# A change to a kernel

A Trainium2 kernel in raw Bass. Each change is traced through the code before it is run; then its result is given, and at the end why.

## The inputs

From the reference program:

~~~python
kernel_name = 'mk_decoder_postln_d2_seqx_r4_91c077'
~~~

The reference program's inputs, by name, type and shape:

~~~text
x: float32 [8, 256, 512]
ctx_2048: float32 [8, 256, 512]
mask_BxSxS2_ff0: float32 [8, 256, 256]
L0_attn_Wq: float32 [512, 2048]
L0_attn_Wk: float32 [512, 1024]
L0_attn_Wv: float32 [512, 1024]
L0_attn_Wg: float32 [512, 8]
L0_attn_Wc: float32 [2048, 512]
L0_attn_bc: float32 [512]
L0_ffn_w_router: float32 [512, 128]
L0_ffn_w_gate: float32 [512, 2048]
L0_ffn_w_up: float32 [512, 2048]
L0_ffn_w_down: float32 [256, 512]
L0_ffn_amplitudes: float32 [128, 8, 2]
L0_ffn_expert_scale: float32 [128]
L0_ffn_shared_w_gate: float32 [512, 512]
L0_ffn_shared_w_up: float32 [512, 512]
L0_ffn_shared_w_down: float32 [512, 512]
L1_attn_Wq: float32 [512, 512]
L1_attn_Wk: float32 [128, 512]
L1_attn_Wv: float32 [128, 512]
L1_attn_memory: float32 [128, 128]
L1_attn_memory_norm: float32 [128, 1]
L1_attn_memory_weight: float32 [1]
L1_xattn_wq: float32 [512, 512]
L1_xattn_bq: float32 [512]
L1_xattn_wk: float32 [512, 512]
L1_xattn_bk: float32 [512]
L1_xattn_wv: float32 [512, 512]
L1_xattn_bv: float32 [512]
L1_xattn_wo: float32 [512, 512]
L1_xattn_bo: float32 [512]
L1_ffn_router_w: float32 [8, 512]
L1_ffn_down_w: float32 [8, 16, 512]
L1_ffn_up_w: float32 [8, 512, 16]
~~~

## The kernel

This version passes the check below. Parts that the changes do not touch are left out, as marked.

~~~python
from contextlib import ExitStack
import numpy as np
import concourse.bass as bass
from concourse import mybir
F32 = mybir.dt.float32
F32R = mybir.dt.float32r
BF16 = mybir.dt.bfloat16
I32 = mybir.dt.int32
ALU = mybir.AluOpType
ACTF = mybir.ActivationFunctionType
AX = mybir.AxisListType
NT = 16
# ... lines 13 to 18 left out
        self.sem, self.base, self.by = sem, base, by
# ... lines 20 to 47 left out
class Kit:
# ... lines 49 to 65 left out
    def flag(self, name, n, by=1):
        f = Flag(self.sem(name), self.told.get(name, 0), by)
# ... lines 68 to 113 left out
        self.K, self.tiles, self.by_act, self.after = K, list(tiles), by_act, after
# ... lines 115 to 233 left out
    before = [0] + [NT + 8 * k for k in range(6)]
# ... lines 235 to 1073 left out
def experts0(K, apart):
# ... lines 1075 to 1108 left out
        base, q = 80 * (p // 2), p % 2
# ... lines 1110 to 1148 left out
    def banks():
        for tick in range(first, last):
# ... lines 1151 to 1153 left out
            if tick < 159:
                for v in out_at.get(tick, ()):
                    R.use(("e_out", v), 1, o_add.upto(v + 1), among=among)
            for v in flip_at.get(tick, ()):
                R.use(("e_flip", v), 1, u_lo.upto(v + 1), among=among)
            if tick >= 159:
                for v in out_at.get(tick, ()):
# ... lines 1161 to 1174 left out
    def tensor(e):
# ... lines 1176 to 1264 left out
        for tick in range(first, last):
# ... lines 1266 to 1270 left out
            if tick < 159:
                for v in out_at.get(tick, ()):
                    out(v)
            for v in flip_at.get(tick, ()):
                flip(v)
            if tick >= 159:
                for v in out_at.get(tick, ()):
# ... lines 1278 to 1289 left out
    def scalar(e):
        for tick in range(first, last):
# ... lines 1292 to 1319 left out
            for v in flip_at.get(tick, ()):
# ... lines 1321 to 1354 left out
    def vector(e):
# ... lines 1356 to 1404 left out
        def add_out(tick):
            for v in out_at.get(tick, ()):
# ... lines 1407 to 1411 left out
        for tick in range(first, last):
# ... lines 1413 to 1423 left out
            for v in flip_at.get(tick, ()):
# ... lines 1425 to 1489 left out
                last_.then_inc(w_lo.sem, 1)
            if tick in down_at:
                k, c = down_at[tick], (2, 4, 0)[down_at[tick]]
                e.wait_ge(*d_hi.upto(k + 1))
                for a in (0, 1):
                    last_ = e.tensor_tensor(DL[:, c + a, :], dst[:, a, :], DH[:, c + a, :].bitcast(F32), ALU.subtract)
                last_.then_inc(d_lo.sem, 1)
            yield
    def sync(e):
        def fetch(w):
            k = w % 10
            if k < 2:
                for a, name in enumerate(("sgate", "sup")):
                    e.dma_start(sg[:, :, 256 * a:256 * a + 256], d[name][:, :, 256 * k:256 * k + 256]).then_inc(in_w.sem, 16)
            else:
                e.dma_start(sg[:, :, :], d["gu"][k - 2]).then_inc(in_w.sem, 16)
        def down(k):
            c = (2, 4, 0)[k]
            e.dma_start(dst[:, :, :], d["wd"][:, c:c + 2, :]).then_inc(in_d.sem, 16)
        for tick in range(first, last):
            if tick == first:
                for x in second_half:
                    e.wait_ge(*x)
                e.dma_start(dst[:, :, :].rearrange("p a c -> p (a c)")[:, 0:512].rearrange("p (k c) -> p k c", k=KC),
                            d["wr"]).then_inc(in_r.sem, 16)
                fetch(0)
            if tick == -4:
                e.wait_ge(*r_hi.upto(1))
                e.wait_ge(*r_lo.upto(1))
                down(0)
                e.wait_ge(*w_lo.upto(1))
                fetch(1)
            if tick == -2:
                for x in old:
                    e.wait_ge(*x)
                e.dma_start(am[:, :, :], d["amp"]).then_inc(in_am.sem, 16)
                e.dma_start(es[:, :], d["es"].rearrange("(n a) -> n a", a=1)).then_inc(in_am.sem, 16)
            if tick in down_at and down_at[tick] < 2:
                e.wait_ge(*d_lo.upto(down_at[tick] + 1))
                down(down_at[tick] + 1)
            if tick >= 0 and tick in split_at and split_at[tick] < 19:
                e.wait_ge(*w_lo.upto(split_at[tick] + 1))
                fetch(split_at[tick] + 1)
            yield
    K.late, K.loadable, K.past_tiles, K.last_split = norms[2:], K.cross_ends, last, max(split_at) + 1
    K.early = (*K.cross_ends, w_lo.upto(20), d_lo.upto(3), r_mm.upto(4), t_mm.upto(152))
    K.ends = (o_mm.upto(48), u_hi.upto(48), o_add.upto(48), t_add.upto(112), w_lo.upto(20), d_lo.upto(3), t_mul.upto(U), *K.cross_ends)
    return Stage(last - first, banks, tensor, scalar, vector, gpsimd, sync)
def attention1(K):
    nc, d, PS, xN, idF = K.nc, K.d, K.PS, K.xN, K.idF
    J, B = 16, 8
    ends, came, late, loadable, early = K.ends, list(K.tx), K.late, K.loadable, K.early
    W = Places(K, 0)
    WH, WL = W("aWH", [128, KC, 768], F32R), W("aWL", [128, KC, 768], F32R)
    wst = K.nc.alloc_sbuf_tensor_at("awst", [128, KC, 768], F32, offset=W.at)
    XH, XL = [], []
    for i in range(2):
        XH.append(W(f"aXH{i}", [128, KC, 256], F32R))
        XL.append(W(f"aXL{i}", [128, KC, 256], F32R))
    QH = [W(f"aQH{i}", [128, 2, 256], F32R) for i in range(2)]
    QL = [W(f"aQL{i}", [128, 2, 256], F32R) for i in range(2)]
    KH, KL, vT = W("aKH", [128, 256], F32R), W("aKL", [128, 256], F32R), W("avT", [128, 256])
    qr = [W(f"aqr{i}", [128, 2, 256]) for i in range(2)]
    e1, sgm = [W("ae0", [128, 2, 256])], [W("sgm0", [128, 2, 256])]
    qs, ks = [W("aqs0", [128, 4, 2, 256], F32R)], [W("aks0", [128, 4, 256], F32R)]
    V = [W("aV0", [128, 2, 8, 32])]
    mw, w1, w0 = W("amw", [128, 1]), W("aw1", [128, 1]), W("aw0", [128, 1])
    mem = W("mem", [128, 130])
    M = [W(f"aM{i}", [128, 2, 16]) for i in range(2)]
    rc, rm = W("arc", [128, 2, 16, 1]), W("arm", [128, 2, 2, 1])
    assert W.at <= K.floor + 44160 + 32768
    qs += [W(f"aqs{i}", [128, 4, 2, 256], F32R) for i in (1, 2, 3)]
    e1.append(W("ae1", [128, 2, 256]))
    sgm.append(W("sgm1", [128, 2, 256]))
    PT = W("aPT", [128, 8, 2, 512])
    ks += [W(f"aks{i}", [128, 4, 256], F32R) for i in (1, 2)]
    V += [W(f"aV{i}", [128, 2, 8, 32]) for i in (1, 2)]
    nT = W("anT", [128, 2, 512])
    mh, ml = W("amh", [16, 256], F32R), W("aml", [16, 256], F32R)
    oN, am = W("aoN", [128, 2, 2, 8, 16]), W("aam", [128, 2, 2, 128])
# ... lines 1570 to 1581 stand in the diff
        put(base - 4, 4, "rows", j)
        for g in (0, 1):
            put(base + 4 * g + 5, 3, "pv", j, g)
        for lag, what in ((11, "fin"), (14, "n1"), (15, "n2"), (16, "n3"), (17, "n4")):
            put(base + lag, 7, what, j)
    put(-27, 7, "gate", 0)
    for i in range(10):
        put(8 * J - 28 + 2 * i, 8, "next_load", 0, i)
    for i in (0, 1):
        put(8 * J - 14 + 4 * i, 8, "next_split", 0, i)
    for p in (0, 1):
        for i in range(4):
            if p:
                put(10 + i, 7, "late_tile", p, i)
            put(5 + 12 * p + i, 7, "late_apply", p, i)
        put(3 + 12 * p, 7, "late_stats", p)
        put(4 + 12 * p, 7, "late_root", p)
    for n in range(11):
        put(-34 + n // 2, 5, "split", 0, n)
    first, alone, last = min(at), -17, max(at) + 1
    plan = [(slot, [what for _, _, what in sorted(at.get(slot, ()), key=lambda x: x[:2])]) for slot in range(first, last)]
    in_w, in_mem, in_mw = K.dma("dma_w"), K.dma("dma_mem", 3), K.dma("dma_mem_weight")
    in_k = [K.dma("dma_stack_k%d" % y, 6 * (3 - y // 2)) for y in range(3)]
    in_q = [K.dma("dma_stack_q%d" % z, 24) for z in range(4)]
    r_in = K.dma("dma_rows_in", 4 * J)
    w_hi, w_lo = K.flag("act_w_hi", 11), K.flag("pool_w_lo", 11)
    g_exp, g_out = K.flag("act_gate", 1), K.flag("dve_gates", 3)
    cleared, ones = K.flag("pool_cleared", 6), K.flag("pool_ones", 3)
    x_mm, x_hi, x_lo = K.flag("pe_turned", B), K.flag("act_x_hi", B), K.flag("dve_x_lo", B)
    k_mm, k_hi, k_lo = K.flag("pe_keys", B), K.flag("act_k_hi", B), K.flag("dve_k_lo", B)
    u_mm, v_in = K.flag("pe_project", B), K.flag("dve_values", B)
    v_mm, v_out = K.flag("pe_values", B), K.flag("act_values", B)
    q_mm, q_raw, q_hi, q_lo = (K.flag("pe_qk", 2 * J), K.flag("act_q", 2 * J), K.flag("act_q_hi", 2 * J),
                               K.flag("pool_q_lo", J))
    l_min, l_max, l_exp, l_out = K.flag("pool_min", J), K.flag("pool_max", J), K.flag("act_elu", J), K.flag("pool_elu", J)
    e_mm, e_out = K.flag("pe_memory", J), K.flag("dve_memory", J)
    s_mm, s_max = K.flag("pe_scores", 8 * J), K.flag("dve_max", 8 * J)
    m_mm, m_hi, m_lo = K.flag("pe_max_turned", J), K.flag("act_max_hi", J), K.flag("dve_max_lo", J)
    t_mm, t_exp = K.flag("pe_scores_turned", 8 * J), K.flag("act_exp", 8 * J)
    p_mm, p_out = K.flag("pe_attended", 2 * J), K.flag("act_attended", 2 * J)
    f_mm, f_out = K.flag("pe_fin", J), K.flag("dve_quotient", J)
    added = K.flag("pool_added", 4 * J)
    blocks = [(4, 0), (4, 1), (5, None)] + [(m, h) for m in range(4) for h in (0, 1)]
    nth, of_tile, n_added = {}, {}, 0
    R, rooms = K.rooms, K.rooms.of
    norms = {}
    for what, j, i in (step for _, slot in plan for step in slot):
        bt = j // 2
        if what in ("fin", "memory"):
            for q in (0, 1):
                n_added += 1
                nth[what, j, q] = n_added, of_tile.get(2 * bt + q)
                of_tile[2 * bt + q] = n_added
                K.tx[2 * bt + q] = (added.upto(n_added),)
        elif what == "n1" and j % 2 and j < 15:
            norms[j] = Norm(K, (j - 1, j), False)
    norms[15] = Norm(K, (14, 15), True)
    def banks():
        for _, slot in plan:
            for what, j, i in slot:
                bt = j // 2
                if what == "turn_hi":
                    R.take(("a_turn", bt), 2)
                elif what == "turn_lo":
                    R.give(("a_turn", bt), 2, x_lo.upto(bt + 1))
                elif what == "key":
                    R.use(("a_key", bt), 1, k_lo.upto(bt + 1))
                elif what == "value":
                    R.use(("a_value", bt), 1, v_in.upto(bt + 1))
                elif what == "query":
                    R.use(("a_query", j, i), 1, q_hi.upto(2 * j + i + 1))
                elif what == "value_turn":
                    R.use(("a_value_turn", bt), 1, v_out.upto(bt + 1))
                elif what == "scores":
                    R.use(("a_s", j, i), 2, s_max.upto(8 * j + i + 1))
                elif what == "rows":
                    R.use(("a_m", j), 1, m_lo.upto(j + 1), pack=True)
                elif what == "turned":
                    R.use(("a_t", j, i), 2, t_exp.upto(8 * j + i + 1))
                elif what == "pv":
                    R.use(("a_pv", j, i), 1, p_out.upto(2 * j + i + 1), pack=True)
                elif what in ("fin", "memory"):
# ... lines 1664 to 1673 left out
    def tensor(e):
# ... lines 1675 to 1680 left out
        for at_slot, slot in plan:
            if at_slot in (-28, alone):
                for w in early if at_slot == -28 else ends:
                    e.wait_ge(*w)
            for what, j, i in slot:
# ... lines 1686 to 1709 left out
                elif what == "query":
# ... lines 1711 to 1723 left out
                elif what == "memory":
# ... lines 1725 to 1791 left out
    def scalar(e):
        for w in loadable:
            e.wait_ge(*w)
        for at_slot, slot in plan:
            if at_slot in (-28, alone):
                for w in early if at_slot == -28 else ends:
                    e.wait_ge(*w)
            for what, j, i in slot:
# ... lines 1800 to 1820 left out
                elif what == "query":
# ... lines 1822 to 1866 left out
    def vector(e):
        step = K.steps(e, "dve_step")
        for at_slot, slot in plan:
            if at_slot in (-28, alone):
                for w in early if at_slot == -28 else ends:
                    e.wait_ge(*w)
            for what, j, i in slot:
# ... lines 1874 to 1881 left out
                elif what == "gate":
                    e.wait_ge(*g_exp.upto(1))
                    step(e.tensor_scalar(w1[:, :], w1[:, :], 1.0, None, ALU.add))
                    e.reciprocal(w1[:, :], w1[:, :]).then_inc(g_out.sem, 1)
                    e.wait_ge(*g_out.upto(1))
                    e.tensor_scalar(w0[:, :], w1[:, :], -1.0, 1.0, ALU.mult, ALU.add).then_inc(g_out.sem, 1)
                    e.wait_ge(*in_mem.upto(3))
                    e.tensor_scalar(mem[:, 0:128], mem[:, 0:128], w1[:, 0:1], None, ALU.mult).then_inc(g_out.sem, 1)
                elif what == "late_tile":
                    late[j].early(e, step, i, i + 1)
                elif what == "late_stats":
                    late[j].stats(e, step, 4)
                    late[j].seed(e, step)
                elif what == "late_root":
                    late[j].newton(e, step)
                    late[j].hand_over(e)
                elif what == "key":
                    b = rooms["a_key", bt][0]
                    if bt:
                        e.wait_ge(*in_k[(bt - 1) % 3].upto(6 * ((bt - 1) // 3 + 1)))
                    e.wait_ge(*k_hi.upto(bt + 1))
                    e.tensor_tensor(KL[:, :], PS[:, b, 0:256], KH[:, :].bitcast(F32), ALU.subtract).then_inc(k_lo.sem, 1)
                elif what == "value":
                    if bt:
                        e.wait_ge(*v_mm.upto(bt))
                    e.wait_ge(*u_mm.upto(bt + 1))
                    e.tensor_copy(vT[:, :], PS[:, rooms["a_value", bt][0], 0:256]).then_inc(v_in.sem, 1)
                elif what == "memory":
                    b = rooms["a_memory", j][0]
                    if j:
                        e.wait_ge(*added.upto(nth["memory", j - 1, 1][0]))
                    e.wait_ge(*e_mm.upto(j + 1))
                    v = PS[:, b:b + 2, :].rearrange("p q (a c) -> p q a c", a=2)
                    step(e.reciprocal(rm[:, :, :, :], v[:, :, :, 128:129]))
                    e.tensor_tensor(am[:, :, :, :], v[:, :, :, 0:128], rm[:, :, :, :].broadcast_to([128, 2, 2, 128]),
                                    ALU.mult).then_inc(e_out.sem, 1)
                elif what == "scores":
                    b = rooms["a_s", j, i][0]
                    if j >= 2 and i == 0:
                        e.wait_ge(*m_mm.upto(j - 1))
                    e.wait_ge(*s_mm.upto(8 * j + i + 1))
                    e.tensor_reduce(M[j % 2][:, :, :].rearrange("x q (h c) -> x h q c", h=2)[:, :, :, i],
                                    PS[:, b:b + 2, :].rearrange("p h (q k) -> p h q k", q=2), AX.X,
                                    ALU.max).then_inc(s_max.sem, 1)
                elif what == "rows":
                    b = rooms["a_m", j][0]
                    e.wait_ge(*m_hi.upto(j + 1))
                    if j:
                        e.wait_ge(*r_in.upto(4 * j))
                    e.scalar_tensor_tensor(out=ml[:, :], in0=PS[0:16, b, 0:256], scalar=-1.0, in1=mh[:, :].bitcast(F32),
                                           op0=ALU.mult, op1=ALU.subtract).then_inc(m_lo.sem, 1)
                elif what == "fin":
                    b = rooms["a_fin", j][0]
                    if j:
                        e.wait_ge(*added.upto(nth["fin", j - 1, 1][0]))
                    e.wait_ge(*f_mm.upto(j + 1))
                    v = PS[:, b:b + 2, :].rearrange("p q (h c) -> p q h c", c=32)
                    step(e.reciprocal(rc[:, :, :, :], v[:, :, :, 16:17]))
                    e.tensor_tensor(oN[:, :, :, :, :].rearrange("p q a h c -> p q (a h) c"), v[:, :, :, 0:16],
                                    rc[:, :, :, :].broadcast_to([128, 2, 16, 16]), ALU.mult).then_inc(f_out.sem, 1)
                elif j in norms and j < 15:
                    if what == "n1":
                        norms[j].stats(e, step)
                    elif what == "n2":
                        norms[j].seed(e, step)
                    elif what == "n3":
                        norms[j].newton(e, step)
                    elif what == "n4":
                        norms[j].apply_dve(e)
            yield
    def gpsimd(e):
        for w in loadable:
            e.wait_ge(*w)
        def clear(y):
            e.memset(ks[y][:, :, :].bitcast(F32), 1.0).then_inc(ones.sem, 1)
            e.memset(V[y][:, :, :, 16:32], 0.0).then_inc(cleared.sem, 1)
            e.wait_ge(*cleared.upto(2 * y + 1))
            e.memset(V[y][:, :, :, 16:17], 1.0).then_inc(cleared.sem, 1)
            e.wait_ge(*cleared.upto(2 * y + 2))
        for at_slot, slot in plan:
# ... lines 1962 to 1969 stand in the diff
                    m, h = blocks[i]
                    e.wait_ge(*w_hi.upto(i + 1))
                    e.tensor_tensor(part(WL, m, h), source(m, h), part(WH, m, h).bitcast(F32),
                                    ALU.subtract).then_inc(w_lo.sem, 1)
                elif what == "query" and i:
                    if j >= 2:
                        e.wait_ge(*in_q[(j - 2) % 4].upto(6 * ((j - 2) // 4 + 1)))
                    e.wait_ge(*q_raw.upto(2 * j + 2))
                    e.wait_ge(*q_hi.upto(2 * j + 2))
                    e.tensor_tensor(QL[j % 2][:, :, :], qr[j % 2][:, :, :], QH[j % 2][:, :, :].bitcast(F32),
                                    ALU.subtract).then_inc(q_lo.sem, 1)
                    e.wait_ge(*q_lo.upto(j + 1))
                    e.tensor_scalar(e1[j % 2][:, :, :], qr[j % 2][:, :, :], 0.0, None, ALU.min).then_inc(l_min.sem, 1)
                    e.wait_ge(*l_min.upto(j + 1))
                    e.tensor_scalar(qr[j % 2][:, :, :], qr[j % 2][:, :, :], 0.0, -1.0, ALU.max, ALU.add).then_inc(l_max.sem, 1)
                elif what == "next_split":
                    if i == 0:
                        for w in (*(f.upto(24) for f in in_q), *(f.upto(6 * (3 - y // 2)) for y, f in enumerate(in_k)),
                                  l_out.upto(J), l_exp.upto(J), v_mm.upto(B)):
                            e.wait_ge(*w)
                    K.next_split(e, i)
                elif what == "elu":
                    if j >= 2:
                        e.wait_ge(*e_mm.upto(j - 1))
                    e.wait_ge(*l_max.upto(j + 1))
                    e.wait_ge(*l_exp.upto(j + 1))
                    e.tensor_tensor(sgm[j % 2][:, :, :], e1[j % 2][:, :, :], qr[j % 2][:, :, :], ALU.add).then_inc(l_out.sem, 1)
                elif what in ("memory", "fin"):
                    e.wait_ge(*(e_out if what == "memory" else f_out).upto(j + 1))
                    for q in (0, 1):
                        t, before = 2 * bt + q, nth[what, j, q][1]
                        c = slice(256 * mp, 256 * mp + 256)
                        src = (am[:, q, :, :].rearrange("p a c -> p (a c)") if what == "memory" else
                               oN[:, q, :, :, :].rearrange("p a h c -> p (a h c)"))
                        for w in came[t] if before is None else (added.upto(before),):
                            e.wait_ge(*w)
                        e.tensor_tensor(xN[:, t, c], src, xN[:, t, c], ALU.add).then_inc(added.sem, 1)
            yield
    def sync(e):
        for at_slot, slot in plan:
            if at_slot == first:
                for w in loadable:
                    e.wait_ge(*w)
                e.dma_start(wst[:, :, :], d["aw"]).then_inc(in_w.sem, 16)
            elif at_slot == -28:
                for w in early:
                    e.wait_ge(*w)
                e.dma_start(mw[:, :], d["memw"].rearrange("(a n) -> a n", a=1).broadcast_to([128, 1])).then_inc(in_mw.sem, 16)
                for h in (0, 1):
                    e.dma_start(mem[64 * h:64 * h + 64, 0:128],
                                d["mem"].rearrange("(p h r) c -> h r p c", h=2, r=16)[h]).then_inc(in_mem.sem, 16)
                e.dma_start(mem[:, 128:129], d["memn"].rearrange("(p h r) c -> h r p c", h=2, r=16),
                            allow_slow_non_contiguous=True).then_inc(in_mem.sem, 16)
            for what, j, i in slot:
                bt, z, y = j // 2, j % 4, (j // 2) % 3
                if what == "key":
                    e.wait_ge(*k_hi.upto(bt + 1))
                    e.wait_ge(*k_lo.upto(bt + 1))
                    if bt < 3:
                        e.wait_ge(*ones.upto(y + 1))
                    else:
                        e.wait_ge(*t_mm.upto(8 * (2 * bt - 4)))
                    for r, s in enumerate((KH, KL, KH)):
                        for h in (0, 1):
                            e.dma_start(ks[y][64 * h + 16 * r:64 * h + 16 * r + 16, :, :].bitcast(F32),
                                        s[64 * h:64 * h + 64, :].bitcast(F32)).then_inc(in_k[y].sem, 16)
                elif what == "query" and i:
                    if j >= 4:
                        e.wait_ge(*t_mm.upto(8 * (j - 3)))
                    elif j == 1:
                        for w in ends:
                            e.wait_ge(*w)
                    e.wait_ge(*q_hi.upto(2 * j + 2))
                    for r in (0, 1, 2):
                        if r == 2:
                            e.wait_ge(*q_lo.upto(j + 1))
                        for h in (0, 1):
                            e.dma_start(qs[z][64 * h + 16 * r:64 * h + 16 * r + 16, :, :, :].bitcast(F32),
                                        (QL if r == 2 else QH)[j % 2][64 * h:64 * h + 64, :, :].bitcast(F32)
                                        ).then_inc(in_q[z].sem, 16)
# ... lines 2050 to 2068 left out
def cross1(K):
# ... lines 2070 to 2117 left out
    def put(slot, order, what, j, i=0):
        at.setdefault(slot, []).append((order, len(at), (what, j, i)))
# ... lines 2120 to 2126 left out
    for i, what in enumerate(("late1", "late2", "late3", "late4")):
        put((2, 6, 10, 12)[i], 6, what, 0)
    for j in range(J):
        base = 8 * j
# ... lines 2131 to 2165 left out
        if j % 2:
            for i, what in zip({5: (24, 24, 25, 26), 7: (16, 16, 16, 16)}.get(j, (22, 23, 26, 29)), ("n1", "n2", "n3", "n4")):
# ... lines 2168 to 2170 left out
    plan = [(slot, [what for _, _, what in sorted(at.get(slot, ()), key=lambda x: x[:2])]) for slot in range(first, last)]
# ... lines 2172 to 2202 left out
    def banks():
        R = K.self_rooms
        for at_slot, slot in plan:
            if at_slot == alone:
# ... lines 2207 to 2263 left out
    def tensor(e):
        for at_slot, slot in plan:
            if at_slot == alone:
# ... lines 2267 to 2407 left out
    def scalar(e):
        for at_slot, slot in plan:
            if at_slot == alone:
# ... lines 2411 to 2489 left out
    def vector(e):
# ... lines 2491 to 2495 left out
        for at_slot, slot in plan:
            if at_slot == alone:
# ... lines 2498 to 2648 left out
    def gpsimd(e):
        step = K.steps(e, "pool_step")
        for at_slot, slot in plan:
            if at_slot == alone:
# ... lines 2653 to 2708 left out
    def sync(e):
        for at_slot, slot in plan:
            if at_slot == alone:
# ... lines 2712 to 3183 left out
~~~

## The check

Each version is built for the chip and then run in the instruction-level simulator with its race detector on. The run must end, and the outputs must be finite and agree with the reference within bounds. A version can fail by a data race, a semaphore race, a deadlock, NaN or inf, wrong values, a read of memory that it has not written, or a refusal by the build. The simulator fills memory that was never written with NaN and refuses most reads of bytes that still belong to an earlier tile.

## Change 1, to the kernel above

~~~diff
--- before.py
+++ after.py
@@ -1570,12 +1570,13 @@
     at = {}
     def put(slot, order, what, j, i=0):
         at.setdefault(slot, []).append((order, len(at), (what, j, i)))
+    behind_rows = {("memory", 0, 0): 9, ("memory", 1, 0): 9, ("query", 2, 1): 3}
     for j in range(J):
         base = 8 * j
         for lead, what, i in (((28, "turn_hi", 0), (27, "turn_lo", 0), (26, "key", 0), (25, "value", 0), (24, "query", 0),
                                (23, "value_turn", 0), (22, "query", 1), (20, "elu", 0), (11, "memory", 0)) if j % 2 == 0 else
                               ((28, "query", 0), (26, "query", 1), (24, "elu", 0), (18, "memory", 0))):
-            put(base - lead, 6, what, j, i)
+            put(base - lead + behind_rows.get((what, j, i), 0), 6, what, j, i)
         for u in range(8):
             put(base - 13 + u, 0, "scores", j, u)
             put(base + u, 1, "turned", j, u)
@@ -1962,8 +1963,8 @@
             if at_slot in (-28, alone):
                 for w in early if at_slot == -28 else ends:
                     e.wait_ge(*w)
-                for y in (0,) if at_slot == -28 else (1, 2):
-                    clear(y)
+            for y in {-28: (0,), -12: (1, 2)}.get(at_slot, ()):
+                clear(y)
             for what, j, i in slot:
                 bt, mp = j // 2, j % 2
                 if what == "split":
~~~

### Trace

1. Hunk 1 adds `behind_rows` and shifts three plan entries later: ("memory",0,0) and ("memory",1,0) by 9 slots, ("query",2,1) by 3. It touches the plan of every engine, PSUM rooms `a_memory` and `a_query`, and the flags q_*, l_*, e_*, added. Hunk 2 moves the `clear(1)`, `clear(2)` memsets on gpsimd from slot -17 to slot -12; buffers ks[1..2], V[1..2], flags ones and cleared.

2. Slots by hand, `put(base - lead + shift, 6, ...)`:
 - j=0, base 0: query 1 at -22, elu at -20, memory -11 → -2.
 - j=1, base 8: query 0 at -20, query 1 at -18, elu at -16, memory -10 → -1.
 - j=2, base 16: key -10, value -9, query 0 at -8, value_turn -7, query 1 -6 → -3, elu at -4, memory at 5.
 - j=3, base 24: query 0 at -4, query 1 at -2, elu at 0, memory at 6.
 - j=4, base 32: query 1 at 10, elu at 12.
 The memory order 0, 1, 2, 3 (-2, -1, 5, 6) is kept. For j=2 the elu slot, -4, now precedes query 1, at -3; no key ("elu",2,0) stands in `behind_rows`.

3. Does moving elu in front of its query matter on gpsimd? The elu branch runs
 `e.wait_ge(*l_max.upto(j + 1))`, for j=2 three increments of l_max. The printed increment of l_max is in the gpsimd branch `elif what == "query" and i:`, whose last line ends `.then_inc(l_max.sem, 1)`. The flag is declared `K.flag("pool_max", J)`, 16 in all, one per j.
 Count on gpsimd in plan order: query(0,1) at -22 makes 1; elu(0) at -20 needs 1; query(1,1) at -18 makes 2; elu(1) at -16 needs 2; elu(2) at -4 needs 3 and finds 2. The third increment is query(2,1) at -3, later in the same instruction stream. GpSimd is a strict FIFO and waits before it goes on, so nothing behind the wait can raise it.

4. Could another engine raise l_max? The name is pool_max, and its total J is used up by the sixteen gpsimd queries with i=1. The printed vector and sync code never increment it; parts of tensor and scalar are left out, but an extra increment there would exceed the declared J. Could sorting save it? `sorted(..., key=lambda x: x[:2])` works inside one slot only, and -4 and -3 are different slots. The stop stands.

5. The same elu also has `e.wait_ge(*e_mm.upto(j - 1))`, one memory matmul group, now traced at -2 on tensor. Tensor might run ahead to it; its waits are left out. This second wait is not needed for the finding.

6. The moved query has another effect: (3,0) at -4 now comes before (2,1) at -3 on tensor and scalar. The room of (3,0) is freed at `q_hi.upto(2 * j + i + 1)` = 7 and that of (2,1) at 6, so the counts no longer match the issue order. The waits of the scalar query are left out. On scalar, elu(2) is also at -4, inserted before query(3,0) since its j is smaller; whether it waits for l_min is in the left-out lines. This is a further possible fault, not a certain one.

7. Memory moved to -2 and -1: `added` is counted through `nth`, built from the plan itself, so memory(0) keeps 1 and 2 and memory(1) 3 and 4. Vector's `added.upto(nth["memory", j - 1, 1][0])` for j=1 is 2, raised by gpsimd at -2. That order holds.

8. Hunk 2: does clear at -12 lose its waits? gpsimd passed `ends` at -17 (`alone`), in front of -12 on its own stream, so those waits still precede it. Consumers: sync key bt=1 at -10 waits `ones.upto(2)`, key bt=2 at 6 waits 3. gpsimd reaches -12 before its stop at -4, with elu(1) at -16 behind it. The cleared counts 2y+1 and 2y+2 stay in order 0, 1, 2. The earliest V[1] use, value_turn bt=1, is at -7; its wait is left out. This hunk shows no fault.

9. Weighing: the self-wait of gpsimd at slot -4 is certain on every schedule and stops QL, elu and the xN additions, so tensor, scalar and sync run dry behind it. The count mismatch of q_hi in step 6 is only possible, and may be reported before the stop as a race, which is the lesser chance. The forecast is a hang: gpsimd waits for l_max 3 that only its own later instruction gives.

Verdict before the run: it deadlocks (chance of passing: 2 in 100).

### Result

The version deadlocked.

~~~text
DeadlockException: Deadlock detected!
simulate(): machine quiescent with 9 timeline(s) still parked — deadlock:
  Core 0: PL waits for PE, PE waits for ACT, ACT waits for PL.
  Core 0: PL is stuck at I-27790 (EventSemaphore, just before kernel.py:1997): pe_memory (Sem217) is 0 and must be >= 1. PE I-10290 (Matmult, kernel.py:1733) would add 1, but comes 4 instructions after I-10286, where PE is stuck; 15 more instructions would add to it.
  Core 0: PE is stuck at I-10286 (EventSemaphore, just before kernel.py:1733): act_q_hi (Sem126) is 101 and must be >= 103. ACT I-18742 (Activation, kernel.py:1829) would add 1, but comes 3 instructions after I-18737, where ACT is stuck; 26 more instructions would add to it.
  Core 0: ACT is stuck at I-18737 (Activation, kernel.py:1848): pool_min (Sem213) is 2 and must be >= 3. PL I-27797 (TensorScalarPtr, kernel.py:1983) would add 1, but comes 4 instructions after I-27790, where PL is stuck; 13 more instructions would add to it.
  Core 0: DVE is stuck at I-24332 (Reciprocal, kernel.py:1916): pe_memory (Sem217) is 0 and must be >= 1. PE I-10290 (Matmult, kernel.py:1733) would add 1, but comes 4 instructions after I-10286, where PE is stuck; 15 more instructions would add to it.
  Core 0: SP is stuck at I-28931 (DMACopy, kernel.py:2048): act_q_hi (Sem126) is 101 and must be >= 102. ACT I-18742 
~~~

## Trying a fix

Steps 3 and 6 found this misorder. PL stops one wait sooner, on pe_memory 1; PE needs act_q_hi 103 (101 present), ACT pool_min 3, which PL's query(2,1) gives behind elu(2). Elu(2) must follow that query, and query(3,0) must too, for q_hi's numbering.

~~~diff
--- before.py
+++ after.py
@@ -1571,5 +1571,5 @@
     def put(slot, order, what, j, i=0):
         at.setdefault(slot, []).append((order, len(at), (what, j, i)))
-    behind_rows = {("memory", 0, 0): 9, ("memory", 1, 0): 9, ("query", 2, 1): 3}
+    behind_rows = {("memory", 0, 0): 9, ("memory", 1, 0): 9, ("query", 2, 1): 3, ("elu", 2, 0): 3, ("query", 3, 0): 1}
     for j in range(J):
         base = 8 * j
~~~

Query(2,1) and query(3,0) share slot -3 in insertion order, so their counts are 6 and 7. Elu(2) at -1 follows its query and memory(0) at -2, whose e_mm increment it needs. Query(3,1) now precedes elu(2), but uses the other buffers of each pair. The remaining risk is a left-out wait on tensor or scalar that relied on the old order, or a room released under a changed order around the moved memory entries. Chance of passing: 80 in 100.

The patched version passed the check.

The pass confirms that the new plan order breaks the wait cycle (not run on a chip). The patch cures it and keeps all three original shifts; elu(2) gives up three slots of lead, now -1 before memory(2) at 5. Smaller shifts of query(2,1) and memory(0) are another place to try. The query(3,0) shift restores the order that counts 6 and 7 assume; no run tested it alone, so "must too" is unproven for the hang.

## Why change 1 failed

The deciding rule comes from the code and the message: each engine's stream follows the plan, so a wait cannot be met by an increment behind it. Before the change, query(2,1) at -6 and memory(0) at -11 both preceded elu(2) at -4. After it, PL's elu(2) waits for memory(0) on PE. PE waits there for q_hi 103, which is count 7 (SP's 102 is count 6 of query(2,1)) and needs query(3,0), behind elu(2) on ACT. ACT's wait is for query(2,1)'s l_min, behind elu(2) on PL. The lines of PE's and ACT's waits are left out; only the message shows those two waits. The Trainium skill's page on PSUM calls ScalarE and GpSimdE queues strict FIFO, so a chip would hang too (not run).

The trace in hindsight. The forecast was right; step 3 decided it: elu(2) precedes query(2,1). Step 5 is right that the hang does not need the e_mm wait; `e_mm.upto(j - 1)` is printed first in the elu branch, though, and there PL is parked. Step 9 is false in "gpsimd waits for l_max 3": that wait is never reached, though it would also have been fatal, with 2 of 3.

Step 6 left open whether ACT's elu waits for l_min; the result shows that it does, so this belongs to the cycle. That rested on left-out lines. Its order mismatch of q_hi is gone in the patched version, where query(2,1) precedes query(3,0) inside slot -3.

To carry over. When one step of a slot plan is moved later, compare its new slot on every engine with each step that waits for its flags, such as elu of j after query(j,1) and after memory(j-2). Compare it also with the other steps that raise the same counted flag, such as query(3,0) for q_hi, and read a branch's waits in printed order.
